# A change to a kernel

A Trainium2 kernel in raw Bass. Each change is traced through the code before it is run; then its result is given, and at the end why.

## The inputs

From the reference program:

~~~python
kernel_name = 'mk_gnn_resnorm_d4_gnn_r32_1e757e'
~~~

The reference program's inputs, by name, type and shape:

~~~text
x: float32 [50000, 256]
src: int32 [25000]
dst: int32 [25000]
edge_attr_256: float32 [25000, 256]
L0_gnn_Wq: float32 [256, 256]
L0_gnn_Wk: float32 [256, 256]
L0_gnn_Wv: float32 [256, 256]
L1_gnn_W1: float32 [256, 256]
L1_gnn_b1: float32 [256]
L1_gnn_W2: float32 [256, 256]
L1_gnn_b2: float32 [256]
L1_gnn_eps: float32 []
L1_gnn_gamma: float32 [256]
L1_gnn_beta: float32 [256]
L2_gnn_W: float32 [256, 256]
L2_gnn_att_src: float32 [8, 32]
L2_gnn_att_dst: float32 [8, 32]
L2_gnn_bias: float32 [256]
L2_gnn_ln_w: float32 [256]
L2_gnn_ln_b: float32 [256]
L3_gnn_Wq: float32 [256, 256]
L3_gnn_bq: float32 [256]
L3_gnn_Wk: float32 [256, 256]
L3_gnn_bk: float32 [256]
L3_gnn_Wv: float32 [256, 256]
L3_gnn_bv: float32 [256]
L3_gnn_We: float32 [256, 256]
L3_gnn_Ws: float32 [256, 256]
L3_gnn_bs: float32 [256]
~~~

## The kernel

This version passes the check below. Parts that the changes do not touch are left out, as marked.

~~~python
from contextlib import ExitStack
import concourse.bass as bass
from concourse import mybir
F32 = mybir.dt.float32
BF16 = mybir.dt.bfloat16
I32 = mybir.dt.int32
ALU = mybir.AluOpType
ACT = mybir.ActivationFunctionType
AX = mybir.AxisListType
P = 128
D = 256
H = 8
C = D // H
KC = D // P
N = 50000
E = 25000
EC = -(-E // P)
EPAD = EC * P
ESPILL = EPAD + P
UNITS = -(-N // (2 * P))
TILES = 2 * UNITS
NPAD = TILES * P
LAST_ROWS = N - (TILES - 2) * P
assert 0 < LAST_ROWS < P
NO_NODE = 65535
SKIP = 1 << 20
BIG = 2.0 ** 100
LN_EPS = 1e-5
HI, LO = 13, 32
assert HI * LO > TILES
WB = TILES // 4
GU = 8
GROUPS_OF_UNITS = -(-UNITS // GU)
WHOLE = UNITS // GU
REST = 2 * (UNITS - WHOLE * GU)
assert WHOLE == GROUPS_OF_UNITS - 1
HALF = EC // 2
assert 2 * HALF == EC and EC == UNITS
GC = P // HI
GROUPS = -(-EC // GC)
SP = mybir.EngineType.SP
def num(piece):
    times, unroll, first = piece
    return first if times is None else times * unroll + first
def ring(piece, size):
    return piece[2] % size
def turn(piece, size):
    times, unroll, first = piece
    return first // size if times is None else times * (unroll // size) + first // size
def had(piece, k):
    return piece[0] is not None or piece[2] >= k
def is_last(piece, total):
    return piece[0] is None and piece[2] == total - 1
# ... lines 54 to 56 left out
    def fixed(s):
        def at(lag):
            return (None, unroll, s - lag) if 0 <= s - lag < total else None
        return at
# ... lines 61 to 67 left out
def run_units(total, depth, body):
    for s in range(total + depth):
        body(s, lambda lag: s - lag if 0 <= s - lag < total else None)
def build(nc, a, out):
    top = ExitStack()
    with top:
        _build(nc, a, out, top)
def _build(nc, a, out, top):
    def dram(name, shape, dt=F32):
        return nc.dram_tensor(name, shape, dt).ap()
    def keep(name, shape, dt=F32):
        return top.enter_context(nc.sbuf_tensor(name, shape, dt))
# ... lines 80 to 90 left out
    def by_unit(table):
        return table.rearrange("(u h p) w -> p u h w", h=2, p=P)
# ... lines 93 to 115 left out
    BV = len(split_biases)
    LOADS = 11 + len(rows) + 2
# ... lines 118 to 121 left out
    def stage(body, tag):
        used = []
        with ExitStack() as ctx:
            def sb(name, shape, dt=F32):
                return ctx.enter_context(nc.sbuf_tensor(f"{tag}_{name}", shape, dt))
            def ps(name, banks=1):
                shape = [P, 512] if banks == 1 else [P, banks, 512]
                return ctx.enter_context(nc.psum_tensor(f"{tag}_{name}", shape, F32))
            def sem(name):
                used.append(nc.alloc_semaphore(f"{tag}_{name}"))
                return used[-1]
            def sems(name, n):
                return [sem(f"{name}{k}") for k in range(n)]
# ... lines 135 to 137 left out
    def gate(eng, spare, sem, value):
        eng.wait_ge(sem, value)
        eng.sem_inc(spare, 1)
    def chained(eng, sem):
        count = [0]
        def link(ins):
            count[0] += 1
            ins.then_inc(sem, 1)
            eng.wait_ge(sem, count[0])
        return link
    def marked(eng, sem):
        count = [0]
        def mark(ins):
            count[0] += 1
            ins.then_inc(sem, 1)
        def settle():
            eng.wait_ge(sem, count[0])
        return mark, settle
    def row(ap, n, parts=P):
        return bass.AP(ap.tensor, ap.offset, [[0, parts], [1, n]])
    def prepare(sb, ps, sem, sems, block):
        ends_c = sb("ends_c", [HALF, 2, 2, P], I32)
# ... lines 160 to 184 left out
        with block() as blk:
# ... lines 186 to 188 left out
                def load(dst, src):
                    act.dma_start(dst, src).then_inc(weights_in, 16)
                    n_loads[0] += 1
# ... lines 192 to 245 left out
            def _(ve):
# ... lines 247 to 283 left out
                link(nc.vector.tensor_tensor(own_counts[:, :, :], cnt_ps[0:GC * HI, 0:GC * LO].rearrange("p (c w) -> p c w", c=GC),
                                             same[0:GC * HI, :, :], ALU.mult))
                link(nc.vector.tensor_reduce(counts[:, :], own_counts[:, :, :].rearrange("p c w -> p w c"), axis=AX.X, op=ALU.add))
                ve.sem_inc(counts_ready, 1)
# ... lines 288 to 291 left out
            def _(pe):
                pe.wait_ge(iotas, 1)
                for n, k in enumerate((1, 0)):
                    pe.wait_ge(cast, n + 1)
                    for half in range(2):
# ... lines 297 to 308 left out
                nc.tensor.matmul(sum_ps[0:HI, 0:LO], fold[0:GC * HI, :], counts[:, :], start=True, stop=True).then_inc(folded, 1)
            assert n_loads[0] == LOADS, n_loads
    def eight_firsts(piece, tiles_of_one):
        _, firsts = nc.values_load_multi_w_load_instructions(first_row[0:1, bass.ds(num(piece) * tiles_of_one, 8)], engines=(SP,),
                                                             min_val=0, max_val=E)
        return firsts
    def by_chunk(table):
        return table[0:EPAD, :].rearrange("(c p) w -> p c w", p=P)
    def one_hot_halves(ve, u, size, hot, hot_ready):
        for h in range(2):
            last = nc.vector.tensor_scalar(hot[:, ring(u, size), h, :], iota[:, :], target_rel[:, bass.ds(num(u) * 2 + h, 1)], None,
                                           ALU.is_equal)
        last.then_inc(hot_ready, 1)
    def one_hot(ve, u, hot, hot_ready, used, hot_out):
        b = ring(u, 4)
        if had(u, 4):
            ve.wait_ge(used, num(u) - 3)
            ve.wait_ge(hot_out[b], turn(u, 4) * 16)
        rel = target_rel[:, bass.ds(num(u) * 2, 2)]
        nc.vector.tensor_tensor(hot[:, b, :, :], rel.unsqueeze(2).to_broadcast([P, 2, P]),
                                iota[:, :].unsqueeze(1).to_broadcast([P, 2, P]), ALU.is_equal).then_inc(hot_ready, 1)
    def norm_buffers(sb, sem, tag):
        t = {"rows": sb(tag + "_rows", [P, 4, 2, D]), "parts": sb(tag + "_parts", [P, 4, 2, 6]),
             "moments": sb(tag + "_moments", [P, 4, 2, 2])}
        for name in ("dev", "rstd", "shift"):
            t[name] = sb(f"{tag}_{name}", [P, 4, 2])
        for name in ("filled", "measured", "merged", "rooted", "inverted", "shifted", "normed"):
            t[name] = sem(f"{tag}_{name}")
        return t
    def norm_measure(ve, t, u):
        ve.wait_ge(t["filled"], num(u) + 1)
        for h in range(2):
            last = nc.vector.bn_stats(t["parts"][:, ring(u, 4), h, :], t["rows"][:, ring(u, 4), h, :])
        last.then_inc(t["measured"], 1)
    def norm_merge(ve, t, u, spare):
        gate(ve, spare, t["measured"], num(u) + 1)
        for h in range(2):
            last = nc.vector.bn_aggr(t["moments"][:, ring(u, 4), h, :], t["parts"][:, ring(u, 4), h, :])
        last.then_inc(t["merged"], 1)
    def norm_root(act, t, u):
        act.wait_ge(t["merged"], num(u) + 1)
        nc.scalar.activation(t["dev"][:, ring(u, 4), :], t["moments"][:, ring(u, 4), :, 1], ACT.Sqrt,
                             bias=eps_ln[:, :]).then_inc(t["rooted"], 1)
    def norm_invert(ve, t, u):
        ve.wait_ge(t["rooted"], num(u) + 1)
        nc.vector.reciprocal(t["rstd"][:, ring(u, 4), :], t["dev"][:, ring(u, 4), :]).then_inc(t["inverted"], 1)
    def norm_shift(ve, t, u):
        ve.wait_ge(t["inverted"], num(u) + 1)
        nc.vector.scalar_tensor_tensor(t["shift"][:, ring(u, 4), :], t["moments"][:, ring(u, 4), :, 0], -1.0,
                                       t["rstd"][:, ring(u, 4), :], ALU.mult, ALU.mult).then_inc(t["shifted"], 1)
    def norm_apply(act, t, u, to):
        act.wait_ge(t["shifted"], num(u) + 1)
        for h in range(2):
            last = nc.scalar.activation(to[:, h, :], t["rows"][:, ring(u, 4), h, :], ACT.Identity,
                                        bias=t["shift"][:, ring(u, 4), h:h + 1], scale=t["rstd"][:, ring(u, 4), h:h + 1])
        last.then_inc(t["normed"], 1)
    def load_unit(sp, u, to, table, arrived, rows_of_last=P):
        if rows_of_last < P and is_last(u, UNITS):
            sp.dma_start(to[0:rows_of_last, 0, :], table[(TILES - 2) * P:N, :]).then_inc(arrived, 16)
        else:
            full = UNITS - (rows_of_last < P)
            sp.dma_start(to, by_unit(table[0:full * 2 * P, :])[:, bass.ds(num(u), 1), :, :].rearrange("p u h w -> p (u h) w"))\
              .then_inc(arrived, 16)
    def load_windows(sp, u, first, pairs):
        if ring(u, 4) == 0:
            first[:] = eight_firsts(u, 2)
        for h in range(2):
            for table, to, arrived in pairs:
                sp.dma_start(to[:, h, :], table[bass.ds(first[ring(u, 4) * 2 + h], P), :]).then_inc(arrived[h], 16)
    def by_head(t):
        return t.rearrange("p u (h c) -> p u h c", h=H)
    def over_head(t):
        return t.unsqueeze(3).to_broadcast([P, 2, H, C])
    def in_halves(bank):
        return bank[:, :].rearrange("p (h w) -> p h w", h=2)
    def both(row):
        return row[:, :].unsqueeze(1).to_broadcast([P, 2, D])
    def layer0(sb, ps, sem, sems, block):
        att = sb("att", [P, 2, D])
        wprod = sb("wprod", [P, D])
        watt = sb("watt", [P, KC, 2 * H])
        b3 = sb("b3", [3, BV * D])
        b3_part = sb("b3_part", [3, BV * D], BF16)
        b3_sum = sb("b3_sum", [3, BV * D])
        more_in = sem("more_in")
        pairs = sb("pairs", [P, GROUPS_OF_UNITS, 2 * P], I32)
        wrow = sb("wrow", [WB, 4, 2 * P], I32)
        wrow_f = sb("wrow_f", [WB, 4, 2 * P])
        inside = sb("inside", [P, TILES])
        below = sb("below", [P, TILES])
        src_f = sb("src_f", [P, TILES])
        xg = sb("xg", [P, 8, 2, D])
        xT = sb("xT", [P, 2, 2, KC, P])
        qs = sb("qs", [P, 2, D])
        prod = sb("prod", [P, 2, D])
        dots = sb("dots", [P, 4, H])
        made = sb("made", [P, 4, D + H])
        xin = sb("xin", [P, 8, 2, D])
        msg = sb("msg", [P, 8, 2, D + H])
        hot = sb("hot", [P, 4, 2, P])
        den = sb("den", [P, 2, 2, H])
# ... lines 410 to 428 left out
        LATE = (EC // 2 + 6) // 8 * 8
        MASKS, WEIGHTS = U0 + 24, U0 + 56
        def chunk_at(s, j):
            return lambda lag: 2 * s + j - lag if 0 <= 2 * s + j - lag < EC else None
        def load_x(eng, u):
            r = u % 8
            if u >= 8:
                eng.wait_ge(ln["filled"], u - 7)
            load_unit(eng, (None, 8, u), xin[:, r, :, :], x, (x_in if u < LATE else late_in)[r], LAST_ROWS)
        def wait_x(eng, u):
            if u < LATE:
                eng.wait_ge(x_in[u % 8], u // 8 * 16 + 16)
            else:
                eng.wait_ge(late_in[u % 8], (u - LATE) // 8 * 16 + 16)
        with block() as blk:
            @blk.gpsimd
            def _(gp):
                for c in range(EC):
# ... lines 447 to 451 left out
                    if c >= 8:
                        gp.wait_ge(turned, c - 7)
                    for k, arrived in enumerate((src_in, dst_in)):
                        gp.indirect_dma_start(out=xg[:, c % 8, k, :], out_offset=None, in_=x,
                                              in_offset=bass.IndirectOffsetOnAxis(ap=edge_rows[:, c, k:k + 1], axis=0))\
# ... lines 457 to 531 left out
            def _(act):
                for k, name in enumerate(("L2_gnn_att_src", "L2_gnn_att_dst")):
                    act.dma_start(att[:, k, :], row(a[name], D)).then_inc(more_in, 16)
                for k, name in enumerate(split_biases):
                    act.dma_start(b3[:, k * D:(k + 1) * D], row(a[name], D, 3)).then_inc(more_in, 16)
                def body(s, at):
# ... lines 538 to 584 left out
            def _(ve):
                link = chained(ve, d)
                link(nc.vector.memset(go_on[:, :, :], 0.0))
                def weights(piece):
# ... lines 589 to 592 left out
                    elif piece <= 2 * KC:
                        k, j = (piece - 1) // 2, (piece - 1) % 2
                        link(nc.vector.tensor_tensor(wprod[:, :], w2_h[:, k, 0:D], att[:, j, :], ALU.mult))
                        link(nc.vector.tensor_reduce(watt[:, k, j * H:(j + 1) * H],
                                                     wprod[:, :].rearrange("p (h c) -> p h c", h=H), axis=AX.X, op=ALU.add))
# ... lines 598 to 602 left out
                    elif piece <= 3 * KC + 4:
# ... lines 604 to 606 left out
                        if k == 0:
                            link(nc.vector.tensor_scalar(b3_sum[:, :], b3_part[:, :], ident[0:3, 0:1], None, ALU.mult))
                        else:
                            link(nc.vector.scalar_tensor_tensor(b3_sum[:, :], b3_part[:, :], ident[0:3, k:k + 1], b3_sum[:, :],
                                                                ALU.mult, ALU.add))
                    else:
                        link(nc.vector.tensor_copy(bias3[0:3, :], b3_sum[:, :]))
                def masks(of, g):
                    if g == 0:
                        ve.wait_ge(pairs_in, 2 * H * 16)
                    target = pairs[of, g, :].rearrange("p (e w) -> p e w", w=2)
                    link(nc.vector.tensor_tensor(go_on[of, g, 1:P], target[:, 1:P, 1], target[:, 0:P - 1, 1], ALU.is_equal))
                    nc.vector.tensor_scalar(fresh[of, g, :], go_on[of, g, :], BIG, -BIG, ALU.mult, ALU.add)
                def body(s, at):
                    if s == U0 - 2:
                        ve.wait_ge(lists_in, 4 * 16)
                        nc.vector.tensor_copy(wrow_f[:, :, :], wrow[:, :, :]).then_inc(lists_cast, 1)
                    if s == U0 - 1:
# ... lines 625 to 628 left out
                        link(nc.vector.tensor_scalar(below[:, :], target_rel[:, :], float(P), None, ALU.is_lt))
                        link(nc.vector.tensor_tensor(inside[:, :], inside[:, :], below[:, :], ALU.mult))
                        link(nc.vector.tensor_scalar(inside[:, :], inside[:, :], -float(SKIP), float(SKIP), ALU.mult, ALU.add))
                        link(nc.vector.tensor_tensor(source_row[:, :], src_f[:, :], inside[:, :], ALU.add))
                    if WEIGHTS <= s < WEIGHTS + 12:
# ... lines 634 to 638 left out
                    for j in range(2):
                        c = chunk_at(s, j)(3)
                        if c is not None:
                            r = c % 4
                            ve.wait_ge(exped, c + 1)
                            nc.vector.tensor_tensor(made[:, r, 0:D].rearrange("p (h c) -> p h c", h=H),
                                                    kv_ps[c % 2][:, D:2 * D].rearrange("p (h c) -> p h c", h=H),
                                                    made[:, r, D:D + H].unsqueeze(2).to_broadcast([P, H, C]), ALU.mult).then_inc(scaled, 1)
                        if j == 0:
                            u = at(U0 + 4)
# ... lines 649 to 660 left out
                        else:
# ... lines 662 to 665 left out
                            if u is not None:
                                ve.wait_ge(inverse, u + 1)
                                nc.vector.tensor_tensor(by_head(mean_msg[:, u % 2, :, :]), by_head(agg[u % 2][:, :, 0:D]),
                                                        over_head(den[:, u % 2, :, :]), ALU.mult).then_inc(divided, 1)
                        c = chunk_at(s, j)(2)
                        if c is not None:
# ... lines 672 to 674 left out
                            if c >= 2:
                                ve.wait_ge(dotted, c - 1)
                            nc.vector.tensor_tensor(prod[:, b, :], kv_ps[b][:, 0:D], qs[:, b, :], ALU.mult).then_inc(prodded, 1)
                        if j == 0:
                            u = at(U0 + 2)
# ... lines 680 to 691 left out
                        if j == 0:
                            u = at(U0 + 4)
                            if u is not None:
                                norm_shift(ve, ln, (None, 8, u))
                        else:
                            u = at(U0 + 2)
# ... lines 698 to 710 left out
    def nodes1(sb, ps, sem, sems, block, att_own):
# ... lines 712 to 725 left out
        inner = norm_buffers(sb, sem, "inner")
        outer = norm_buffers(sb, sem, "outer")
        agg_ps, zT_ps, hid_ps, xT_ps, h_ps = ps("agg"), ps("zT_ps"), ps("hid_ps"), ps("xT_ps"), ps("h_ps", 2)
        out_ps = [ps(f"out_ps{k}") for k in range(2)]
# ... lines 730 to 738 left out
        with block() as blk:
            @blk.sync
            def _(sp):
                def body(at):
                    u = at(0)
                    if u:
                        if had(u, 8):
                            sp.wait_ge(outer["filled"], num(u) - 7)
                        load_unit(sp, u, xin[:, ring(u, 8), :, :], x1_d, x_in[ring(u, 8)])
                    u = at(3)
                    if u:
                        sp.wait_ge(hot_ready, num(u) + 1)
                        sp.dma_start(hot_d[bass.ds(num(u), 1), :, :].rearrange("u p w -> p (u w)"),
                                     hot[:, ring(u, 4), :, :].rearrange("p h w -> p (h w)")).then_inc(hot_out[ring(u, 4)], 16)
# ... lines 753 to 756 left out
            def _(gp):
                gp.memset(near_rows[:, :, :, :], 0.0).then_inc(zeroed, 1)
                def body(at):
# ... lines 760 to 780 left out
                    if u:
                        gp.wait_ge(outer["normed"], num(u) + 1)
                        if had(u, 4):
                            gp.wait_ge(x2_out[ring(u, 4)], turn(u, 4) * 16)
# ... lines 785 to 788 left out
            def _(ve):
                def body(at):
                    u = at(2)
                    if u:
# ... lines 793 to 796 left out
                        nc.vector.scalar_tensor_tensor(z[:, ring(u, 2), :, :], xin[:, ring(u, 8), :, :], gin[:, 0:1],
                                                       agg_ps[:, :].rearrange("p (h w) -> p h w", h=2), ALU.mult, ALU.add)\
                            .then_inc(added, 1)
                    u = at(0)
# ... lines 801 to 814 left out
                    if u:
                        norm_measure(ve, outer, u)
                    u = at(7)
                    if u:
# ... lines 819 to 822 left out
                        for h in range(2):
                            last = nc.vector.scalar_tensor_tensor(scaled[:, b, h, :], inner["rows"][:, ring(u, 4), h, :],
                                                                  inner["moments"][:, ring(u, 4), h, 0:1], rows["L1_gnn_gamma"][:, :],
                                                                  ALU.subtract, ALU.mult)
                        last.then_inc(gamma_done, 1)
                    u = at(7)
# ... lines 829 to 831 left out
                    if u:
                        norm_invert(ve, outer, u)
                    u = at(6)
                    if u:
                        norm_merge(ve, inner, u, spare_ve)
                    u = at(8)
                    if u:
                        norm_merge(ve, outer, u, spare_ve)
                    u = at(7)
                    if u:
                        ve.wait_ge(gamma_done, num(u) + 1)
                        ve.wait_ge(inner["inverted"], num(u) + 1)
                        if had(u, 2):
                            ve.wait_ge(outer["filled"], num(u) - 1)
                        for h in range(2):
                            last = nc.vector.scalar_tensor_tensor(affine[:, ring(u, 2), h, :], scaled[:, ring(u, 2), h, :],
                                                                  inner["rstd"][:, ring(u, 4), h:h + 1], rows["L1_gnn_beta"][:, :],
                                                                  ALU.mult, ALU.add)
                        last.then_inc(beta_done, 1)
                    u = at(9)
                    if u:
                        norm_shift(ve, outer, u)
                    u = at(7)
                    if u:
                        ve.wait_ge(beta_done, num(u) + 1)
                        if had(u, 4):
                            ve.wait_ge(outer["normed"], num(u) - 3)
                        nc.vector.scalar_tensor_tensor(outer["rows"][:, ring(u, 4), :, :], affine[:, ring(u, 2), :, :], 0.0, xin[:, ring(u, 8), :, :],
                                                       ALU.max, ALU.add).then_inc(outer["filled"], 1)
                run_steps(ve, UNITS, 9, body)
            @blk.tensor
            def _(pe):
                pe.wait_ge(zeroed, 1)
                def body(at):
# ... lines 866 to 908 left out
                    if u:
                        pe.wait_ge(outer["normed"], num(u) + 1)
                        if had(u, 1):
                            pe.wait_ge(x_copied, num(u))
# ... lines 913 to 929 left out
            def _(act):
                def body(at):
                    u = at(10)
                    if u:
                        if had(u, 4):
                            act.wait_ge(x2_biased, num(u) - 3)
                            act.wait_ge(x_turned, num(u) - 3)
                        norm_apply(act, outer, u, x2[:, ring(u, 4), :, :])
                    u = at(12)
                    if u:
# ... lines 940 to 966 left out
                            .then_inc(z_copied, 1)
                    u = at(6)
                    if u:
                        norm_root(act, inner, u)
                    u = at(8)
                    if u:
                        norm_root(act, outer, u)
                    u = at(13)
                    if u:
                        act.wait_ge(x2_biased, num(u) + 1)
                        act.dma_start(unit_rows(x2_d, u), x2b[:, ring(u, 4), :, :]).then_inc(x2_out[ring(u, 4)], 16)
                        act.wait_ge(h_copied, num(u) + 1)
                        act.dma_start(unit_rows(hh_d, u), hh[:, ring(u, 4), :, :]).then_inc(h_out[ring(u, 4)], 16)
                run_steps(act, UNITS, 13, body)
                for k in range(4):
                    for s in (x2_out, h_out):
                        act.wait_ge(s[k], 16 * (UNITS // 4))
    def unit_rows(table, u):
        return by_unit(table)[:, bass.ds(num(u), 1), :, :].rearrange("p u h w -> p (u h) w")
    def of_group(g):
        return 2 * min(GU, UNITS - GU * g)
    def head_columns(t, n):
        return t[:, 0:n * H].rearrange("p (h w) -> p w h", h=H)
    def spread(row, n):
        return row[0:n, :].unsqueeze(1).to_broadcast([n, 2, P])
    def top_run(g, n, run, of_edges):
        return nc.vector.tensor_tensor_scan(run, fresh[0:n, g, 0:P], of_edges, -BIG, ALU.add, ALU.max)
    def back_over(g, n, to, run):
        return nc.vector.tensor_tensor_scan(to[:, ::-1], fresh[0:n, g, 1:P + 1][:, ::-1], run[:, ::-1], -BIG, ALU.add, ALU.max)
    def sum_run(g, n, run, of_edges):
        return nc.vector.tensor_tensor_scan(run, go_on[0:n, g, 0:P], of_edges, 0.0, ALU.mult, ALU.add)
    def nodes2(sb, ps, sem, sems, block, att_own):
        NR, HR, XR, WR, HOT, LATER = 16, 5, 9, 4, 19, 12
        near_rows = sb("near_rows", [P, NR, 2, D + H])
        hot = sb("hot", [P, HOT, 2, P])
        turned = sb("turned", [P, 2, 4, P])
        attr = sb("attr", [P, 4, D])
        att_edge = sb("att_edge", [P, 2, 2, P])
        near_score = sb("near_score", [P, P])
        e_row = sb("e_row", [P, 4, D])
        fifth = sb("fifth", [P, 2, P])
        top = sb("top", [P, P])
        total = sb("total", [P, P])
        share = sb("share", [P, 2, P])
        own_first = sb("own_first", [P, 2, P])
        xin = sb("xin", [P, XR, 2, D])
        hin = sb("hin", [P, HR, 2, D])
        weighted = sb("weighted", [P, WR, 2, D])
        own = sb("own", [P, WR, 2, D])
        x3 = sb("x3", [P, 4, 2, D])
        inner = {"parts": sb("inner_parts", [P, 4, 2, 6]), "moments": sb("inner_moments", [P, 4, 2, 2]),
                 "dev": sb("inner_dev", [P, 4, 2]), "rstd": sb("inner_rstd", [P, 4, 2]), "shift": sb("inner_shift", [P, 4, 2])}
        for name in ("filled", "measured", "merged", "rooted", "inverted", "shifted", "normed"):
            inner[name] = sem("inner_" + name)
        outer = norm_buffers(sb, sem, "outer")
        agg = [ps(f"agg{k}") for k in range(4)]
        work_ps, score_ps, share_ps, own_ps = ps("work_ps"), ps("score_ps"), ps("share_ps"), ps("own_ps")
        near_in, attr_in, x_in, h_in = sems("near_in", NR), sems("attr_in", 4), sems("x_in", XR), sems("h_in", HR)
        e_stored, stored = sems("e_stored", 4), sems("stored", 4)
        zeroed, hot_in, both_turned, both_copied = sem("zeroed"), sems("hot_in", HOT), sem("both_turned"), sem("both_copied")
        e_done, e_copied, near_all, score_summed, fifth_ready = (sem("e_done"), sem("e_copied"), sem("near_all"),
                                                                 sem("score_summed"), sem("fifth_ready"))
        less_ready, exped, share_ready, share_turned, chain = (sem("less_ready"), sem("exped"), sem("share_ready"), sem("share_turned"),
                                                               sem("chain"))
        first_copied, weighed, own_summed, own_done, based, scaled_done, spare_ve = (
            sem("first_copied"), sem("weighed"), sem("own_summed"), sem("own_done"), sem("based"),
            sem("scaled_done"), sem("spare_ve"))
        e_rows = by_chunk(e_d)
        edge_attr = a["edge_attr_256"]
        with block() as blk:
            @blk.gpsimd
            def _(gp):
                def body(s, at):
                    u = at(0)
                    if u is not None:
                        if u < NR:
                            gp.wait_ge(zeroed, u + 1)
                        else:
                            gp.wait_ge(weighed, u - NR + 1)
                        for h in range(2):
                            gp.indirect_dma_start(out=near_rows[:, u % NR, h, :], out_offset=None, in_=hh_d,
                                                  in_offset=bass.IndirectOffsetOnAxis(ap=source_row[:, 2 * u + h:2 * u + h + 1], axis=0),
                                                  bounds_check=NPAD - 1, oob_is_err=False).then_inc(near_in[u % NR], 16)
                    u = at(17)
                    if u is not None:
                        gp.wait_ge(own_done, u + 1)
                        gp.wait_ge(x_in[u % XR], u // XR * 16 + 16)
                        gp.tensor_tensor(own[:, u % WR, :, :], own[:, u % WR, :, :], xin[:, u % XR, :, :], ALU.add).then_inc(based, 1)
                    u = at(21)
                    if u is not None:
                        scaled = outer["rows"][:, u % 4, :, :]
                        gp.wait_ge(scaled_done, u + 1)
                        gp.tensor_tensor(scaled, scaled, xin[:, u % XR, :, :], ALU.add).then_inc(outer["filled"], 1)
                run_units(UNITS, 21, body)
            @blk.sync
            def _(sp):
                def body(s, at):
                    u = at(0)
                    if u is not None:
                        if u >= HOT:
                            sp.wait_ge(inner["filled"], u - HOT + 1)
                        sp.dma_start(hot[:, u % HOT, :, :].rearrange("p h w -> p (h w)"), hot_d[u, :, :]).then_inc(hot_in[u % HOT], 16)
                    u = at(13)
                    if u is not None:
                        if u >= HR:
                            sp.wait_ge(own_done, u - HR + 1)
                        sp.dma_start(hin[:, u % HR, :, :], hh_d[2 * u * P:(2 * u + 2) * P, 0:D].rearrange("(h p) w -> p h w", p=P))\
                          .then_inc(h_in[u % HR], 16)
# ... lines 1075 to 1079 left out
                    if u is not None:
                        if u >= XR:
                            sp.wait_ge(outer["filled"], u - XR + 1)
                        sp.dma_start(xin[:, u % XR, :, :], x2_d[2 * u * P:(2 * u + 2) * P, :].rearrange("(h p) w -> p h w", p=P))\
                          .then_inc(x_in[u % XR], 16)
# ... lines 1085 to 1092 left out
            def _(pe):
                def body(s, at):
                    g = at(11)
                    if g is not None and g % GU == 0:
# ... lines 1097 to 1100 left out
                        if g:
                            pe.wait_ge(share_ready, g)
                        for k, first in enumerate((near_score[:, 0:n], att_edge[:, g % 2, 0, 0:n])):
                            nc.tensor.matmul(score_ps[0:n, k * P:(k + 1) * P], first, ident[:, :], start=True, stop=False)
                            last = nc.tensor.matmul(score_ps[0:n, k * P:(k + 1) * P], att_edge[:, g % 2, 1, 0:n], ident[:, :], start=False, stop=True)
# ... lines 1106 to 1130 left out
                            last = nc.tensor.matmul(cols, ident[:, :], own[:, u % WR, h, :], start=False, stop=True)
                        last.then_inc(inner["filled"], 1)
                    u, e, k = at(2), at(2 + LATER), s - 2
                    if u is not None or e is not None:
                        pe.wait_ge(both_copied, k + 1)
                        if e is not None:
                            for j in range(KC):
                                last = nc.tensor.matmul(work_ps[:, 0:D], turned[:, k % 2, 2 + j, :], w3_e[:, j, :], start=j == 0, stop=j == KC - 1)
                        if u is not None:
                            for h in range(2):
                                last = nc.tensor.matmul(work_ps[:, D + h * 2 * H:D + (h + 1) * 2 * H], turned[:, k % 2, h, :],
                                                        att_own[:, 2 * u + h, :], start=True, stop=True)
                        last.then_inc(e_done, 1)
                    g = at(15)
                    if g is not None and g % GU == 0:
                        g //= GU
                        n = of_group(g) * H
                        pe.wait_ge(share_ready, g + 1)
                        if g:
                            pe.wait_ge(weighed, GU * g)
                            pe.wait_ge(own_done, GU * g)
                        nc.tensor.transpose(share_ps[:, 0:n], share[0:n, 0, :], ident[0:n, 0:n])
                        nc.tensor.transpose(own_ps[:, P:P + n], share[0:n, 1, :], ident[0:n, 0:n]).then_inc(share_turned, 1)
                    u = at(15)
                    if u is not None:
                        pe.wait_ge(first_copied, u // GU + 1)
                        if u >= 1:
                            pe.wait_ge(own_done, u)
                        for h in range(2):
                            w = (2 * u + h) % (2 * GU)
                            last = nc.tensor.matmul(own_ps[:, w * H:(w + 1) * H], hot[:, u % HOT, h, :],
                                                    head_columns(own_first[:, u // GU % 2, :], of_group(u // GU))[:, w, :],
                                                    start=True, stop=True)
                        last.then_inc(own_summed, 1)
                run_units(UNITS, 18, body)
            @blk.vector
            def _(ve):
                mark, settle = marked(ve, chain)
                def body(s, at):
                    if s < NR:
                        nc.vector.memset(near_rows[:, s, :, :], 0.0).then_inc(zeroed, 1)
                    tops, shares = (g // GU if g is not None and g % GU == 0 else None for g in (at(12), at(14)))
                    u = at(20)
                    if u is not None:
                        norm_invert(ve, inner, (None, 8, u))
                    u = at(23)
                    if u is not None:
                        norm_invert(ve, outer, (None, 8, u))
                    u = at(20)
                    if u is not None:
                        norm_shift(ve, inner, (None, 8, u))
                    u = at(23)
                    if u is not None:
                        norm_shift(ve, outer, (None, 8, u))
                    g = tops
                    if g is not None:
                        n = of_group(g) * H
                        ve.wait_ge(fifth_ready, g + 1)
                        mark(nc.vector.tensor_tensor(score_ps[0:n, 0:2 * P], fifth[0:n, :, :].rearrange("p k e -> p (k e)"),
                                                     score_ps[0:n, 0:2 * P], ALU.max))
                    g = shares
                    if g is not None:
                        n = of_group(g) * H
                        ve.wait_ge(exped, g + 1)
                        mark(sum_run(g, n, score_ps[0:n, 2 * P:3 * P], score_ps[0:n, 0:P]))
                    u = at(16)
                    if u is not None:
                        w = 2 * u % (2 * GU)
                        ve.wait_ge(own_summed, u + 1)
                        ve.wait_ge(h_in[u % HR], u // HR * 16 + 16)
                        if u >= WR:
                            ve.wait_ge(inner["filled"], u - WR + 1)
                        less_one = own_ps[:, w * H:(w + 2) * H].rearrange("p (h w) -> p h w", h=2)
                        nc.vector.scalar_tensor_tensor(by_head(own[:, u % WR, :, :]), over_head(less_one), 1.0, by_head(hin[:, u % HR, :, :]),
                                                       ALU.add, ALU.mult).then_inc(own_done, 1)
                    g = tops
                    if g is not None:
                        n = of_group(g) * H
                        settle()
                        mark(top_run(g, n, score_ps[0:n, 2 * P:3 * P], score_ps[0:n, 0:P]))
                    u = at(19)
                    if u is not None:
                        ve.wait_ge(inner["filled"], u + 1)
                        for h in range(2):
                            last = nc.vector.bn_stats(inner["parts"][:, u % 4, h, :], agg[u % 4][:, h * D:(h + 1) * D])
                        last.then_inc(inner["measured"], 1)
                    g = tops
                    if g is not None:
                        n = of_group(g) * H
                        settle()
                        mark(back_over(g, n, top[0:n, :], score_ps[0:n, 2 * P:3 * P]))
                    g = shares
                    if g is not None:
                        n = of_group(g) * H
                        settle()
                        mark(back_over(g, n, total[0:n, :], score_ps[0:n, 2 * P:3 * P]))
                    u = at(22)
                    if u is not None:
                        norm_measure(ve, outer, (None, 8, u))
                    g = tops
                    if g is not None:
                        n = of_group(g) * H
                        settle()
                        mark(nc.vector.tensor_tensor(top[0:n, :], top[0:n, :], score_ps[0:n, P:2 * P], ALU.max))
# ... lines 1235 to 1240 left out
                    if u is not None:
                        ve.wait_ge(inner["normed"], u + 1)
                        if u >= 4:
                            ve.wait_ge(outer["normed"], u - 3)
                        nc.vector.tensor_tensor(outer["rows"][:, u % 4, :, :], in_halves(agg[u % 4]), both(rows["L2_gnn_ln_w"]), ALU.mult)\
                            .then_inc(scaled_done, 1)
                    g = tops
# ... lines 1248 to 1261 left out
                    if u is not None:
                        of_tiles = head_columns(share_ps, of_group(u // GU))
                        ve.wait_ge(share_turned, u // GU + 1)
                        if u >= WR:
                            ve.wait_ge(inner["filled"], u - WR + 1)
                        nc.vector.tensor_tensor(by_head(weighted[:, u % WR, :, :]), by_head(near_rows[:, u % NR, :, 0:D]),
                                                over_head(of_tiles[:, 2 * u % (2 * GU):2 * u % (2 * GU) + 2, :]), ALU.mult).then_inc(weighed, 1)
                    g = shares
                    if g is not None:
                        n = of_group(g) * H
                        settle()
                        if g:
                            ve.wait_ge(share_turned, g)
                        nc.vector.tensor_tensor(share[0:n, 0, :], score_ps[0:n, 0:P], total[0:n, :], ALU.mult)
                        mark(nc.vector.tensor_tensor(score_ps[0:n, P:2 * P], score_ps[0:n, P:2 * P], total[0:n, :], ALU.mult))
                    u = at(22)
                    if u is not None:
                        norm_merge(ve, outer, (None, 8, u), spare_ve)
                    g = shares
                    if g is not None:
                        n = of_group(g) * H
                        settle()
                        nc.vector.scalar_tensor_tensor(share[0:n, 1, :], score_ps[0:n, P:2 * P], -1.0, fresh[0:n, g, 0:P],
                                                       ALU.add, ALU.mult).then_inc(share_ready, 1)
                run_units(UNITS, 23, body)
            @blk.scalar
            def _(act):
                def body(s, at):
# ... lines 1290 to 1317 left out
                    if u is not None:
                        act.wait_ge(inner["shifted"], u + 1)
                        for h in range(2):
                            last = nc.scalar.activation(agg[u % 4][:, h * D:(h + 1) * D], agg[u % 4][:, h * D:(h + 1) * D], ACT.Identity,
                                                        bias=inner["shift"][:, u % 4, h:h + 1], scale=inner["rstd"][:, u % 4, h:h + 1])
                        last.then_inc(inner["normed"], 1)
                    u = at(23)
                    if u is not None:
                        if u >= 4:
                            act.wait_ge(stored[u % 4], u // 4 * 16)
                        norm_apply(act, outer, (None, 8, u), x3[:, u % 4, :, :])
                    u = at(19)
                    if u is not None:
# ... lines 1331 to 1346 left out
                    if u is not None:
                        norm_root(act, outer, (None, 8, u))
                    g = at(12)
                    if g is not None and g % GU == 0:
# ... lines 1351 to 1363 left out
                    if u is not None:
                        act.wait_ge(outer["normed"], u + 1)
                        act.dma_start(x3_d[2 * u * P:(2 * u + 2) * P, :].rearrange("(h p) w -> p h w", p=P), x3[:, u % 4, :, :])\
                           .then_inc(stored[u % 4], 16)
# ... lines 1368 to 1370 left out
    def edges3(sb, ps, sem, sems, block):
# ... lines 1372 to 1386 left out
        with block() as blk:
            @blk.gpsimd
            def _(gp):
                for c in range(EC):
                    if c >= 8:
                        gp.wait_ge(turned, c - 7)
                    for k, arrived in enumerate((src_in, dst_in)):
                        gp.indirect_dma_start(out=xg[:, c % 8, k, :], out_offset=None, in_=x3_d,
                                              in_offset=bass.IndirectOffsetOnAxis(ap=edge_rows[:, c, k:k + 1], axis=0))\
                          .then_inc(arrived[c % 8], 16)
            @blk.sync
            def _(sp):
                def body(at):
                    c = at(0)
                    if had(c, 8):
                        sp.wait_ge(joined, num(c) - 7)
                    sp.dma_start(e_row[:, ring(c, 8), :], e_rows[:, bass.ds(num(c), 1), :].rearrange("p c w -> p (c w)"))\
                      .then_inc(e_in[ring(c, 8)], 16)
                run_steps(sp, EC, 0, body)
# ... lines 1406 to 1456 left out
            def _(ve):
                def body(at):
                    c = at(3)
                    if c:
                        ve.wait_ge(joined, num(c) + 1)
                        ve.wait_ge(q_biased, num(c) + 1)
                        if had(c, 2):
                            ve.wait_ge(dotted, num(c) - 1)
                        nc.vector.tensor_tensor(prod[:, ring(c, 2), :], kv[:, ring(c, 8), 0:D], qs[:, ring(c, 2), :], ALU.mult)\
                            .then_inc(prodded, 1)
                    c = at(2)
# ... lines 1468 to 1489 left out
    def nodes3(sb, ps, sem, sems, block):
        MR, XR, WR = 24, 8, 6
# ... lines 1492 to 1503 left out
        y = sb("y", [P, 4, 2, D])
        ln = {"parts": sb("ln_parts", [P, 4, 2, 6]), "moments": sb("ln_moments", [P, 4, 2, 2]),
              "dev": sb("ln_dev", [P, 4, 2]), "rstd": sb("ln_rstd", [P, 4, 2]), "shift": sb("ln_shift", [P, 4, 2])}
        for name in ("measured", "merged", "rooted", "inverted", "shifted", "normed"):
            ln[name] = sem("ln_" + name)
        agg = [ps(f"agg{k}") for k in range(4)]
        xT_ps = [ps(f"xT_ps{k}") for k in range(2)]
        score_ps, share_ps = ps("score_ps"), ps("share_ps")
        x_in, msg_in, stored = sems("x_in", XR), [sems(f"msg_in{k}", 2) for k in range(MR)], sems("stored", 4)
        hot_ready, weighed, x_turned, x_copied, summed, spare_ve = (sem("hot_ready"), sem("weighed"), sem("x_turned"), sem("x_copied"),
# ... lines 1514 to 1516 left out
        def group_at(at):
            return lambda lag: at(lag) // GU if at(lag) is not None and at(lag) % GU == 0 else None
        with block() as blk:
# ... lines 1520 to 1522 left out
                def body(s, at):
                    u = at(0)
                    if u is not None:
                        r = u % MR
                        if u >= MR:
                            sp.wait_ge(weighed, u - MR + 1)
                        load_windows(sp, (None, 8, u), first, [(msg3_d, msg[:, r, :, :], msg_in[r])])
                    u = at(12)
                    if u is not None:
                        if u >= XR:
                            sp.wait_ge(x_turned, u - XR + 1)
                        load_unit(sp, (None, 8, u), xin[:, u % XR, :, :], x3_d, x_in[u % XR])
                run_units(UNITS, 12, body)
            @blk.vector
            def _(ve):
                mark, settle = marked(ve, chain)
                def body(s, at):
# ... lines 1540 to 1549 left out
                    if u is not None:
                        norm_shift(ve, ln, (None, 8, u))
                    u = at(17)
                    if u is not None:
                        of_tiles = head_columns(share_ps, of_group(u // GU))
                        ve.wait_ge(share_turned, u // GU + 1)
                        if u >= WR:
                            ve.wait_ge(summed, u - WR + 1)
                        nc.vector.tensor_tensor(by_head(weighted[:, u % WR, :, :]), by_head(msg[:, u % MR, :, 0:D]),
                                                over_head(of_tiles[:, 2 * u % (2 * GU):2 * u % (2 * GU) + 2, :]), ALU.mult).then_inc(weighed, 1)
                    g = group(10)
                    if g is not None:
# ... lines 1562 to 1575 left out
                    if g is not None:
                        n = of_group(g) * H
                        settle()
                        if g:
                            ve.wait_ge(share_turned, g)
                        nc.vector.tensor_tensor(share[0:n, :], grown[0:n, :], total[0:n, :], ALU.mult).then_inc(share_ready, 1)
                    u = at(20)
                    if u is not None:
                        ve.wait_ge(summed, u + 1)
                        for h in range(2):
                            last = nc.vector.bn_stats(ln["parts"][:, u % 4, h, :], agg[u % 4][:, h * D:(h + 1) * D])
                        last.then_inc(ln["measured"], 1)
                    g = group(10)
# ... lines 1589 to 1607 left out
            def _(pe):
                def body(s, at):
# ... lines 1610 to 1618 left out
                    if g is not None:
                        n = of_group(g) * H
                        pe.wait_ge(share_ready, g + 1)
                        if g:
                            pe.wait_ge(weighed, GU * g)
                        nc.tensor.transpose(share_ps[:, 0:n], share[0:n, :], ident[0:n, 0:n]).then_inc(share_turned, 1)
                    u = at(18)
                    if u is not None:
# ... lines 1627 to 1650 left out
            def _(act):
                def body(s, at):
# ... lines 1653 to 1661 left out
                    if u is not None:
                        if u >= 4:
                            act.wait_ge(stored[u % 4], u // 4 * 16)
                        act.wait_ge(ln["shifted"], u + 1)
                        for h in range(2):
                            last = nc.scalar.activation(y[:, u % 4, h, :], agg[u % 4][:, h * D:(h + 1) * D], ACT.Identity,
                                                        bias=ln["shift"][:, u % 4, h:h + 1], scale=ln["rstd"][:, u % 4, h:h + 1])
                        last.then_inc(ln["normed"], 1)
                    u = at(20)
# ... lines 1671 to 1701 left out
    def layers_1_and_2():
        with ExitStack() as ctx:
            att_own = ctx.enter_context(nc.sbuf_tensor("att_own", [P, TILES, 2 * H], F32))
            stage(lambda *tools: nodes1(*tools, att_own), "nodes1")
            stage(lambda *tools: nodes2(*tools, att_own), "nodes2")
# ... lines 1707 to 1711 left out
_INS = ["x", "src", "dst", "edge_attr_256", "L0_gnn_Wq", "L0_gnn_Wk", "L0_gnn_Wv", "L1_gnn_W1", "L1_gnn_b1", "L1_gnn_W2",
# ... lines 1713 to 1715 left out
def kernel(**inputs):
# ... lines 1717 to 1721 left out
    for name in _INS:
# ... lines 1723 to 1725 left out
        args[name] = nc.dram_tensor("in_" + name, shape, mybir.dt.from_np(value.dtype), kind="ExternalInput").ap()
    out = nc.dram_tensor("out", (N, D), F32, kind="ExternalOutput").ap()
# ... lines 1728 to 1731 left out
~~~

## The check

Each version is built for the chip and then run in the instruction-level simulator with its race detector on. The run must end, and the outputs must be finite and agree with the reference within bounds. A version can fail by a data race, a semaphore race, a deadlock, NaN or inf, wrong values, a read of memory that it has not written, or a refusal by the build. The simulator fills memory that was never written with NaN and refuses most reads of bytes that still belong to an earlier tile. The race detector takes semaphore waits and drains, with what follows from them, as order. Queue order serves between TensorE's matmuls and transposes, except in the row-tile case below; on another engine it does not order a compute instruction's write after an earlier compute instruction's read, whatever the distance. It also counts as data races, when nothing orders them, two engines on one PSUM bank and 32-partition quadrant, reads included; two matmuls from different row tiles of one tiling mode into one bank and quadrant; and two Pool instructions in which different Q7 cores both read or both write the same 16 partitions, the cores being counted from each operand's start partition. A wait on an engine's compute instruction covers its earlier compute instructions. Most reads of SBUF or PSUM bytes last written under another tensor's name are refused, padding included.

## Change 1, to the kernel above

~~~diff
--- before.py
+++ after.py
@@ -1014,13 +1014,14 @@
         weighted = sb("weighted", [P, WR, 2, D])
         own = sb("own", [P, WR, 2, D])
         x3 = sb("x3", [P, 4, 2, D])
-        inner = {"parts": sb("inner_parts", [P, 4, 2, 6]), "moments": sb("inner_moments", [P, 4, 2, 2]),
-                 "dev": sb("inner_dev", [P, 4, 2]), "rstd": sb("inner_rstd", [P, 4, 2]), "shift": sb("inner_shift", [P, 4, 2])}
+        inner = {"parts": sb("inner_parts", [P, 4, 2, 6]), "dev": sb("inner_dev", [P, 4, 2]), "rstd": sb("inner_rstd", [P, 4, 2]), "shift": sb("inner_shift", [P, 4, 2])}
         for name in ("filled", "measured", "merged", "rooted", "inverted", "shifted", "normed"):
             inner[name] = sem("inner_" + name)
         outer = norm_buffers(sb, sem, "outer")
         agg = [ps(f"agg{k}") for k in range(4)]
         work_ps, score_ps, share_ps, own_ps = ps("work_ps"), ps("score_ps"), ps("share_ps"), ps("own_ps")
+        for k, t in enumerate((inner, outer)):
+            t["moments"] = share_ps[:, P + k * 16:P + (k + 1) * 16].rearrange("p (u h m) -> p u h m", h=2, m=2)
         near_in, attr_in, x_in, h_in = sems("near_in", NR), sems("attr_in", 4), sems("x_in", XR), sems("h_in", HR)
         e_stored, stored = sems("e_stored", 4), sems("stored", 4)
         zeroed, hot_in, both_turned, both_copied = sem("zeroed"), sems("hot_in", HOT), sem("both_turned"), sem("both_copied")
~~~

### Trace

1. The diff, in its order.
 - Hunk line 1: the `inner` dictionary of `nodes2` loses its SBUF buffer `inner_moments`; `parts`, `dev`, `rstd`, `shift` stay.
 - Hunk line 2: a loop sets `inner["moments"]` to `share_ps[:, 128:144]` and `outer["moments"]` to `share_ps[:, 144:160]`, each viewed as [P, 4, 2, 2] fp32. The buffer that `norm_buffers` made for `outer` stays allocated and unused. No semaphore changes.

2. Do shapes and columns fit? 4*2*2 = 16 matches each slice. A full group has `of_group(g) * H` = 16*8 = 128, so the transpose writes `share_ps[:, 0:128]` at most. The columns are disjoint from 128 to 159, within 512. Bytes do not overlap; the bank is shared, on all four quadrants.

3. Are the operands legal? `bn_aggr` on VectorE now writes fp32 to PSUM, a 4-byte dtype. `norm_root` has ScalarE read PSUM. `norm_shift` takes `moments` from PSUM and `rstd` from SBUF, so one PSUM tensor input. Every slot is written by `norm_merge` before `norm_root` and `norm_shift` read it, through `merged` and `inverted`. The has_written bits are not altered by VectorE, and nothing accumulates in this bank. No fault in operands.

4. Who touches the bank now? PE: `nc.tensor.transpose(share_ps[:, 0:n], ...)`. VectorE: the `weighted` multiply reads `of_tiles = head_columns(share_ps, ...)`; both merges write; both `norm_shift` calls read. ScalarE: both `norm_root` calls read. The Trainium skill's PSUM page says that any two different engines on one bank and quadrant collide, reads against reads included and disjoint columns included. Every cross-engine pair therefore needs order.

5. Is the outer root ordered against VectorE? The outer merge of u stands at `at(22)`, near the end of step u+22. The next VectorE touch of the bank is a `norm_shift` in step u+23, behind `norm_invert(ve, outer, ...)`, which waits `rooted` >= u+1. Between the merge and that wait, the printed work is only the shares operation on `score_ps`, `fresh` and `share`, and the inner invert on `dev` and `rstd`. That pair is closed by the `rooted` wait.

6. Is the inner root ordered likewise? The inner merge line is left out, but its place is bounded: it needs `measured` from `bn_stats` at `at(19)`, and `norm_invert(ve, inner, ...)` at the start of step u+20 waits for `rooted` >= u+1. The only omitted VectorE lines between are 1235-1240 and 1248-1261, and both stand before the `weighted` multiply. So within step u+19 VectorE issues merge inner u, then the `weighted` multiply, then from step 22 on the outer merge.
 Step 22 by hand: inner merge of u=3 brings `inner["merged"]` to 4, and ScalarE may then start the root of u=3, reading columns 140 to 143. VectorE goes on to the `weighted` multiply, with waits on `share_turned` and `inner["filled"]`, both raised by PE, and then `norm_merge(ve, outer, ...)` of u=0, waiting only on `outer["measured"]`, VectorE's own. Neither waits for `inner["rooted"]` >= 4; that comes at the start of step 23. ScalarE reads the bank while VectorE reads columns below 128 and writes from 144. Nothing printed orders them. The same happens in step 19 with u=0 against the `weighted` read, and in middle steps such as 1000.

7. Is the transpose ordered against the moments? Group g=1 waits `share_ready` >= 2, `weighed` >= 8 and `own_done` >= 8. Once VectorE has finished `weighed` for u=7, PE may write columns 0 to 127. VectorE's next wait for that group is `own_summed` >= 9 before `own_done` of u=8, one step later; PE raises it behind the transpose. Between them stand the outer merge at `at(22)` (from step 22 on) and both `norm_shift` calls. For the lag of `weighed`, the `at(...)` line is left out, but the order within the step is printed. With any lag from 15 on (the transpose of group 0 is at 15), u=7 falls in step 22 or later, so the outer merge is present. A second unordered pair, PE write against VectorE write, follows. The old SBUF moments had no such exposure.

8. Could something else be met before? No wait or increment was removed, so deadlock and semaphore races are unaffected. Values written and read are the same in order of dependence. The race of step 6 begins near step 19 of `nodes2` and repeats for nearly every unit; it is absent only if the hidden lines held a wait for `rooted`, which the printed `norm_invert` position makes unlikely. The forecast is a data race by PSUM bank conflict, first likely between ScalarE's inner root and VectorE's `weighted` read or outer merge, with the transpose pair behind it.

Verdict before the run: it fails with a data race (chance of passing: 3 in 100).

### Result

The version failed with a data race.

~~~text
PsumBankConflict: PSUM bank conflict (core 0): Activation READ(nodes2_share_ps) and the earlier DVE READ(nodes2_share_ps) both use PSUM bank 6, partitions 0-31, and nothing orders them: the earlier instruction is DVE instruction #7012 and engine Activation is only synchronized with DVE instructions through #7011.
Prior Instruction I-38730 : DVE TensorTensor wait:S[nodes2_share_turned]>=1 out=[dt.float32@nodes2_weighted_set+1536:[[2048, 128], [1, 512]]] in=[dt.float32@nodes2_near_rows_set+1584:[[8448, 128], [264, 2], [1, 256]], dt.float32@nodes2_share_ps_set+6:[[512, 128], [1, 2], [16, 8], [0, 32]]] op=AluOpType.mult  update:S[nodes2_weighed]++1
Current Instruction I-45665 : ACT Activation wait:S[nodes2_inner_merged]>=1 out=[dt.float32@nodes2_inner_dev_set:[[8, 128], [1, 2]]] in=[dt.float32@nodes2_share_ps_set+129:[[512, 128], [2, 2]], dt.float32@eps_ln_set:[[1, 128], [1, 1]], 1, 0] func=ActivationFunctionType.Sqrt  update:S[nodes2_inner_rooted]++1
~~~

## Trying a fix

Step 6 found it: DVE #7012 is the `weighted` multiply of u=3 (offset 1536), and the Activation with `inner_merged` >= 1 is the inner root of u=0, synchronized only through #7011. Step 7's PE pair and the outer merge need order too.

~~~diff
--- before.py
+++ after.py
@@ -1216,4 +1216,14 @@
                             last = nc.vector.bn_stats(inner["parts"][:, u % 4, h, :], agg[u % 4][:, h * D:(h + 1) * D])
                         last.then_inc(inner["measured"], 1)
+                    u = at(16)
+                    if u is not None:
+                        of_tiles = head_columns(share_ps, of_group(u // GU))
+                        ve.wait_ge(share_turned, u // GU + 1)
+                        if u >= WR:
+                            ve.wait_ge(inner["filled"], u - WR + 1)
+                        nc.vector.tensor_tensor(by_head(weighted[:, u % WR, :, :]), by_head(near_rows[:, u % NR, :, 0:D]),
+                                                over_head(of_tiles[:, 2 * u % (2 * GU):2 * u % (2 * GU) + 2, :]), ALU.mult).then_inc(weighed, 1)
+                        if u % GU == GU - 1:
+                            ve.wait_ge(share_turned, u // GU + 2)
                     g = tops
                     if g is not None:
@@ -1261,11 +1271,4 @@
                         norm_merge(ve, inner, (None, 8, u), spare_ve)
                     u = at(16)
-                    if u is not None:
-                        of_tiles = head_columns(share_ps, of_group(u // GU))
-                        ve.wait_ge(share_turned, u // GU + 1)
-                        if u >= WR:
-                            ve.wait_ge(inner["filled"], u - WR + 1)
-                        nc.vector.tensor_tensor(by_head(weighted[:, u % WR, :, :]), by_head(near_rows[:, u % NR, :, 0:D]),
-                                                over_head(of_tiles[:, 2 * u % (2 * GU):2 * u % (2 * GU) + 2, :]), ALU.mult).then_inc(weighed, 1)
                     g = shares
                     if g is not None:
@@ -1278,4 +1281,5 @@
                     u = at(22)
                     if u is not None:
+                        ve.wait_ge(inner["rooted"], min(u + 4, UNITS))
                         norm_merge(ve, outer, (None, 8, u), spare_ve)
                     g = shares
~~~

The multiply now precedes the inner merge, so `merged` covers it. At a group's end `share_turned` holds both merges behind the transpose, which `weighed` places after earlier roots. The outer merge waits for the inner root, and the next step's inverts cover the rest. The new risk is a deadlock: left-out ScalarE copies that PE needs before the transpose could stand behind a root. Their lags make that unlikely, so passing is likely. Chance of passing: 80 in 100.

The patched version passed the check.

The pass bears out the cause and shows no deadlock. The patch cures the fault and keeps both tables in `share_ps`. It gives up overlap: the outer merge waits for the inner root, and after every eighth unit VectorE waits for the next transpose. The patch's context lines print the inner merge's place and the lag 16 of `weighted`; the lag of the inner merge and those of the ScalarE copies rest on left-out lines. No run tested the `share_turned` and `rooted` waits alone; the patched version was not run on a chip.

## Why change 1 failed

The deciding rule is per bank and 32-partition quadrant, reads included and disjoint columns included; the Trainium skill's PSUM page states it. Before the change the separate SBUF tables kept ScalarE's roots and VectorE's merges off this bank.

A chip would be exposed too: the same page measured ScalarE-read with VectorE-read raising `PSUM_COLLISION`, with mostly wrong data for the readers. This kernel on a chip is not run.

The trace in hindsight. The forecast was right, by the reported cause. Step 6 decided it, naming the exact pair.

Two slips in step 6. The first is "reading columns 140 to 143": the root takes only `moments[..., 1]`, so for unit 3 it reads 141 and 143. The second is "middle steps such as 1000": `UNITS` is 196 and `run_units(UNITS, 23, body)` ends at step 218, so there is no step 1000. The conclusion stands, since the pair recurs in middle steps such as 100.

The place of the inner merge and the lag of `weighted` rested on left-out lines. Units 3 and 0 meeting back to back fit lag 16, and settle the doubt about a hidden `rooted` wait.

Step 7's second fault, the group 1 transpose against the outer merge, follows from printed waits, but no run showed it alone. The patched version orders that pair by the wait on `share_turned` after the moved multiply.

To carry over. When a small table moves from SBUF into a PSUM bank already in use, list every engine that touches the bank. Check order between each cross-engine pair that shares a 32-partition quadrant of it, reads against reads and disjoint columns included, especially what the producer issues after its increment and before it waits for the consumer.
